# A change to a kernel

A Trainium2 kernel in raw Bass. Each change is traced through the code before it is run; then its result is given, and at the end why.

## The inputs

From the reference program:

~~~python
kernel_name = 'mk_early_fusion_d2_tok_img768_r4_f39c64'
~~~

The reference program's inputs, by name, type and shape:

~~~text
x: float32 [2, 3, 64, 64]
txt: float32 [2, 32, 192]
L0_tok_W0: float32 [64, 48]
L0_tok_b0: float32 [64]
L0_tok_W1: float32 [64, 192]
L0_tok_b1: float32 [64]
L0_tok_W2: float32 [64, 768]
L0_tok_b2: float32 [64]
L0_tok_Wf: float32 [192, 192]
L0_tok_bf: float32 [192]
L0_tok_idx0: int32 [4096]
L0_tok_idx1: int32 [1024]
L0_tok_idx2: int32 [256]
L0_attn_Wq: float32 [192, 192]
L0_attn_Wk: float32 [192, 192]
L0_attn_Wv: float32 [192, 192]
L0_attn_Wo: float32 [192, 192]
L0_ffn_Wg: float32 [3, 192]
L0_ffn_W1: float32 [3, 192, 768]
L0_ffn_b1: float32 [3, 768]
L0_ffn_W2: float32 [3, 768, 192]
L0_ffn_b2: float32 [3, 192]
L1_attn_W_qkv: float32 [192, 576]
L1_attn_b_qkv: float32 [576]
L1_attn_W_proj: float32 [192, 192]
L1_attn_b_proj: float32 [192]
L1_ffn_w1: float32 [192, 96]
L1_ffn_b1: float32 [96]
L1_ffn_w2: float32 [96, 8]
L1_ffn_b2: float32 [8]
L1_ffn_down_w: float32 [8, 192, 256]
L1_ffn_down_b: float32 [8, 256]
L1_ffn_up_w: float32 [8, 256, 192]
L1_ffn_gamma: float32 [192]
L1_ffn_beta: float32 [192]
~~~

## The kernel

This version passes the check below. Parts that the changes do not touch are left out, as marked.

~~~python
from contextlib import ExitStack
import concourse.bass as bass
from concourse import mybir
F32 = mybir.dt.float32
BF16 = mybir.dt.bfloat16
I32 = mybir.dt.int32
U32 = mybir.dt.uint32
ALU = mybir.AluOpType
ACT = mybir.ActivationFunctionType
AX = mybir.AxisListType
NB = 2
P = 128
IMG, TXT = 256, 32
T = IMG + TXT
TP = 3 * P
SIZES = (P, P, TXT)
D = 192
HF = D // 2
NH, HD = 12, 16
HPG = 4
NG = NH // HPG
VW = 32
F0 = 768
NF = F0 // P
E0 = 3
E1, D1 = 8, 256
G1 = 96
TOPK = 115
KEYW = (T, T - P, TXT)
KEYAT = (0, T, 2 * T - P)
CAUSAL = sum(KEYW)
TILES = 2 * NH + NG
SW = T + 2
# ... lines 34 to 42 stand in the diff
PR = 4
PTR = 2 * HPG
LAG = 3
GT = TILES // NG
BATCHES = NB * NG
COUNTS = 3
MARK = COUNTS + 1
PROBS = COUNTS + 2
STAGES = COUNTS + 3
ACT_COUNTS = {1: 7, 2: 9, 3: 7}
POOL_SUBS = (0, 1, 3, 4, 6, 7)
AIM = TOPK - 4
NEAR = 4
START = 0.275
ROOT = float(0x1fbd1df5)
REACH = 120
SLOPE = 111
WORK = 3
def parts_of_group():
    return ((0, HPG), (HPG, HPG), (2 * HPG, 1))
# ... lines 63 to 90 left out
def order():
    out = []
    for word in PLAN.split():
        name, *at = word.split(".")
        if not at:
            out.append((name,))
            continue
        first, _, last = at[-1].partition("-")
        out += [(name, *map(int, at[:-1]), n) for n in range(int(first), int(last or first) + 1)]
    return out
ORDER = order()
def counted_by():
    out, act, dve = {}, 0, 0
    for name, *args in ORDER:
        if name == "tile" and args[1] in ACT_COUNTS:
            i, k, t = args
            act += t < ACT_COUNTS[k]
            dve += t >= ACT_COUNTS[k]
            out[i, k] = (act, dve)
    return out
def tile_heads():
    out = []
    for g in range(NG):
        out += [(g, hh, c) for c in range(2) for hh in range(HPG)]
        out.append((g, None, 2))
    return out
def part_of(t):
    return t // HPG
def plan_banks():
# ... lines 120 to 130 stand in the diff
            if args[0] == 0 and args[1] != 1:
                keys += [("down0", 0, args[1] // 2)]
        elif (name, args[0]) == ("up1", 1):
            keys += [(name, *args, part) for part in range(2)]
        elif name in ("up0", "qk", "token_sum", "spread1", "y_norm", "found", "gate0", "gate1", "logits1", "route0"):
            keys += [(name, *args)]
        elif name == "scores0":
            keys += [("s0", args[0], args[1] * HPG + hh) for hh in range(HPG)]
        elif name == "tile" and args[1] == PROBS and args[2] > 0:
            keys += [("pt", args[0], args[2] - 1)]
        elif name == "drain" and args[1] == GT:
            keys += [("pt", args[0], GT - 1)]
        elif name == "part":
            keys += [("s1", args[0], args[1] + k) for k in range(args[2])]
    return {key: (n % RING, n // RING) for n, key in enumerate(keys)}
def fusion_program(nc, a, out):
    USES = plan_banks()
    COUNTED = counted_by()
    ctx = ExitStack()
    with ctx:
# ... lines 151 to 153 left out
        def sem(*name):
            if name not in sems:
                sems[name] = ctx.enter_context(nc.semaphore("_".join(map(str, name))))
            return sems[name]
# ... lines 158 to 166 left out
        w_qk = [sb(f"w_qk{i}", [P, 2, 2 * NG, P]) for i in range(2)]
        w_v = [sb(f"w_v{i}", [P, 2, D]) for i in range(2)]
        w_o = [sb(f"w_o{i}", [HF, 2, D]) for i in range(2)]
# ... lines 170 to 173 left out
        w_g0 = sb("w_g0", [HF, 2, E0])
        b_up0 = sb("b_up0", [P, NB, NF])
        b_dn0 = sb("b_dn0", [1, NB, D])
        w_g1 = sb("w_g1", [P, 2, G1])
        b_g1 = sb("b_g1", [G1, 1])
        w_l1 = sb("w_l1", [G1, E1])
        b_l1 = sb("b_l1", [1, E1])
        b_z = sb("b_z", [P, E1, 2])
        gamma = sb("gamma", [P, D])
        beta = sb("beta", [P, D])
        pool_sb = sb("score_store", [P, NB, TILES * SW])
        scores = pool_sb[:].rearrange("p b (t n) -> p b t n", t=TILES)
        used = [0, 0]
        def share(b, parts, *shape):
            n = 1
            for k in shape:
                n *= k
            at = used[b]
            used[b] += n
            assert used[b] <= TILES * SW
            letters = "abcd"[0:len(shape)]
            return pool_sb[0:parts, b, at:at + n].rearrange(
# ... lines 196 to 202 stand in the diff
        pixels = share(1, P, PIX, LO)
        iota_lo = share(1, P, 1, LO)
        picked = share(1, P, 3, 2 * PIX * LO).rearrange("p k (a f l) -> p k a f l", a=2, f=PIX)
        used[1] = 0
        w_up0 = share(1, P, 2, F0)
        hid0 = share(1, P, NF, T)
        w_dn0 = share(1, P, NF, D)
        patch0 = share(0, P, 2, 16, NB * 3)
        patch1 = share(0, P, 8, NB * 12)
        patch2 = share(0, P, 2, NB * 48)
        seq0 = share(0, P, 2, NB, 48)
        seq1 = share(0, P, NB, 96)
        seq2 = share(0, P, NB, 96)
        t0 = share(0, 48, 2, NB, P)
        t1 = share(0, 96, NB, 2, 64)
        t2 = share(0, 96, NB, 8, 16)
        o1 = share(0, 64, NB, 64)
        o2 = share(0, 16, NB, 64)
        y_a = share(0, P, 2, NB, P)
        y_b = share(0, 64, 2, NB, P)
        w_tok1 = share(0, 96, 2, 64)
        w_tok2 = share(0, 96, 8, 64)
        w_tok0 = share(0, 48, 64)
        b_f = share(0, P, D)
        wf_a = share(0, P, D)
        wf_b = share(0, 64, D)
        interp1 = share(0, 64, IMG)
        interp2 = share(0, 16, IMG)
        zT = sb("zT", [P, ZG, 2, T])
        used[0] = 0
        w_z = share(0, P, E1, 2, D1)
        w_u = share(0, P, E1, 2, D)
# ... lines 235 to 242 left out
        xT = sb("xT", [P, NB, 2, TP])
        queries = sb("queries", [P, NB, NG, T])
        keys = sb("keys", [P, NB, NG, TP])
# ... lines 246 to 248 left out
        y_sb = sb("y_sb", [P, 2, TP])
# ... lines 250 to 252 left out
        attT = sb("attT", [HF, NB, 2, TP])
# ... lines 254 to 261 left out
        xmean = sb("xmean", [HF, NB, 2])
# ... lines 263 to 283 left out
        ps = sb("ps", [P, PR, TP])
        sq = sb("sq", [P, SQR, CAUSAL])
        psT = sb("psT", [P, PTR, TP])
        gT = sb("gT", [G1, NB, TP])
# ... lines 288 to 299 left out
        banks = ctx.enter_context(nc.psum_tensor("banks", [P, 8, 512], F32))
        y_bank = [banks[:, 5 + i, 0:T] for i in range(2)]
        token_out = [banks[:, 7, 0:2 * D], banks[0:TXT, 5, 0:D]]
        bank_full = [sem("bank_full", k) for k in range(RING)]
        bank_free = [sem("bank_free", k) for k in range(RING)]
        def filled(eng, *key):
            k, n = USES[key]
            eng.wait_ge(bank_full[k], n + 1)
            return banks[:, k, :]
        def emptied(eng, *key):
            k, n = USES[key]
            eng.wait_ge(bank_free[k], n + 1)
        def free_of(*key):
            return bank_free[USES[key][0]]
        def parts_done(n):
            return n // GT * len(parts_of_group()) + part_of(n % GT) + 1
        def outputs_made(eng, n):
            b, e = divmod(n, E1)
            if b == 0:
                eng.wait_ge(sem("out1_ready"), 2 * (e + 1))
# ... lines 320 to 332 stand in the diff
            ("att0", [(w_qk[0][0:HF], "w_qk0"), (w_v[0][0:HF], "w_v0"), (w_o[0], "w_o0"), (mask, "mask")]),
            ("ffn0", [(w_g0, "w_g0")]),
            ("att1", [(w_qk[1][0:HF], "w_qk1"), (w_v[1][0:HF], "w_v1"), (w_o[1], "w_o1"), (b_qk, "b_qk"),
                      (b_v, "b_v"), (b_o, "b_o"), (iota8, "iota8"), (own_rows, "own_rows")]),
            ("ffn1", [(w_g1[0:HF], "w_g1"), (b_g1, "b_g1"), (w_l1, "w_l1"), (b_l1, "b_l1"), (b_z, "b_z"),
                      (gamma, "gamma"), (beta, "beta")]),
        ]
        N_LOADS = {k: 16 * len(v) for k, v in LOADS}
        def loaded(eng, group):
            eng.wait_ge(sem("loaded", group), N_LOADS[group])
        @block.sync
        def _(sp):
            for group, items in LOADS:
                for dst, name in items:
                    sp.dma_start(dst[:], a[name] if isinstance(name, str) else name).then_inc(sem("loaded", group), 16)
                if group == "pixels":
                    sp.wait_ge(sem("resid_zero"), 1)
                    for b in range(NB):
                        sp.dma_start(resid[0:TXT, b, 2, :], a["txt"][b]).then_inc(sem("text_in"), 16)
            for b in range(NB):
# ... lines 353 to 355 left out
                if b:
                    filled(sp, "up0", b - 1, NF - 1)
                for n in range(2):
                    sp.dma_start(w_up0[0:HF, :, n * F0 // 2:(n + 1) * F0 // 2],
# ... lines 360 to 362 left out
                if b:
                    filled(sp, "down0", b - 1, 1)
# ... lines 365 to 368 left out
            for e in range(E1):
                sp.dma_start(w_z[0:HF, e], a["w_z"][:, e]).then_inc(sem("experts_in", e), 16)
# ... lines 371 to 377 left out
        def _(pool):
            pool.memset(resid[:, :, 2, :], 0.0).then_inc(sem("resid_zero"), 1)
            pool.memset(ident[:], 0.0).then_inc(sem("ident"), 1)
            pool.wait_ge(sem("ident"), 1)
            pool.affine_select(out=ident[:], in_=ident[:], compare_op=ALU.not_equal, fill=1.0, base=0,
                               pattern=[[-1, P]], channel_multiplier=1).then_inc(sem("ident"), 1)
            loaded(pool, "idx")
            def gather(dst, src, col, done):
                pool.indirect_dma_start(out=dst, out_offset=None, in_=src,
                                        in_offset=bass.IndirectOffsetOnAxis(ap=idx[:, col:col + 1], axis=0)).then_inc(done, 16)
            for k in range(8):
                gather(patch1[:, k, :], a["x1"], 32 + k, sem("patch1_in"))
            for k in range(2):
                gather(patch2[:, k, :], a["x2"], 40 + k, sem("patch2_in"))
            for gh in range(2):
                for s in range(2 * PICKS[gh], GROUP):
                    gather(patch0[:, gh, s, :], a["x0"], 16 * gh + s, sem("patch0_in", gh))
            pool_steps = [0]
            def step(ins):
                pool_steps[0] += 1
# ... lines 398 to 403 stand in the diff
            step(pool.memset(bracket[:, :, 1, 1, :], float(REACH)))
            step(pool.memset(bracket[:, :, 2, 1, :], -float(REACH)))
            settle()
            def first_guess(i):
                b, g = divmod(i, NG)
                cs = slice(g * GT, (g + 1) * GT)
                emptied(pool, "s1", i, GT - 1)
                emptied(pool, "spread1", b)
                mean = scores[:, b, cs, T]
                w = bracket[:, b, :, 0, cs]
                step(pool.tensor_tensor(w, spread[:, b, cs].unsqueeze(1).to_broadcast([P, 3, GT]),
                                        factor[:].unsqueeze(2).to_broadcast([P, 3, GT]), ALU.mult))
                settle()
                pool.tensor_tensor(w, w, mean.unsqueeze(1).to_broadcast([P, 3, GT]), ALU.add).then_inc(sem("guess_ready", i), 1)
                pool.tensor_scalar(nbias[:, b, cs], smax[:, b, cs], -1.0 / TINY, None, ALU.mult).then_inc(sem("nbias_ready", i), 1)
            def draw_in(i, r):
                b, g = divmod(i, NG)
                cs = slice(g * GT, (g + 1) * GT)
                by_act, by_dve = COUNTED[i, r + 1]
                if by_act:
# ... lines 424 to 446 left out
            def spread_last(b):
                loaded(pool, "att1")
                if b:
                    filled(pool, "spread1", b - 1)
# ... lines 451 to 461 left out
                pool.tensor_tensor(key_var[:], own_rows[:, :, 0].unsqueeze(1).to_broadcast([P, NG, HPG]),
                                   keys[:, b, :, T + 1].unsqueeze(2).to_broadcast([P, NG, HPG]), ALU.mult).then_inc(sem("squares_ready", b), 1)
# ... lines 464 to 487 left out
                    loaded(pool, "ffn1")
                    add_to_residual(beta, 3, b)
                elif name == "tile":
                    i, k, t = args
                    if k == MARK and t in POOL_SUBS:
                        sub(i, t)
                elif name == "leave":
                    i, k = args
                    if k == 0:
                        first_guess(i)
                    elif k in ACT_COUNTS:
                        draw_in(i, k - 1)
                elif name == "finish":
                    deviation(4, *args)
        @block.scalar
        def _(act):
            def out_of(ins, *key):
                ins.then_inc(free_of(*key), 1)
            def image():
                act.wait_ge(sem("ones_set"), 1)
# ... lines 508 to 513 stand in the diff
                    pt = filled(act, "t0", gh)
                    out_of(act.activation(t0[:, gh, :, :].rearrange("p b n -> p (b n)"), pt[0:48, 0:NB * P], ACT.Copy), "t0", gh)
                    for b in range(NB):
                        py = filled(act, "y", gh, b)
                        act.activation(y_a[:, gh, b, :], py[:, 0:P], ACT.Identity, bias=b_tok01[:, 0:1]).then_inc(sem("y_a_ready"), 1)
                        out_of(act.activation(y_b[:, gh, b, :], py[0:64, P:2 * P], ACT.Identity, bias=b_tok2[:, 0:1]), "y", gh, b)
            def half_out(dst, name, i, b):
                p = filled(act, name, i, b, 0)
                out_of(act.activation(dst[0:HF, b, 0, :], p[0:HF, 0:TP], ACT.Copy), name, i, b, 0)
            def qk_out(i, b, j):
                if j // NG == i:
                    return
                p = filled(act, "qk", i, b, j)
                if i == 0:
                    ins = act.activation(keys[:, b, j - NG, 0:T], p[:, 0:T], ACT.Copy)
                else:
                    act.wait_ge(sem("b_q_ready"), 1)
                    ins = act.activation(queries[:, b, j, :], p[:, 0:T], ACT.Identity, scale=0.25 * TINY, bias=b_q[:, j:j + 1])
                out_of(ins, "qk", i, b, j)
            def square(b, h):
                n = b * NH + h
                p = filled(act, "s0", b, h)
                if n >= SQR:
                    act.wait_ge(sem("sq_used"), (n - SQR) // HPG + 1)
                out_of(act.activation(sq[:, n % SQR, :], p[:, 0:CAUSAL], ACT.Square, scale=0.25, bias=ones_col[:, 0:1]), "s0", b, h)
# ... lines 539 to 542 left out
            def hidden0(b, f):
                if f == 0:
                    act.wait_ge(sem("up_bias_in", b), 16)
                    if b:
                        filled(act, "down0", b - 1, 1)
                p = filled(act, "up0", b, f)
                out_of(act.activation(hid0[:, f, :], p[:, 0:T], ACT.Gelu, bias=b_up0[:, b, f:f + 1]), "up0", b, f)
            def exp_tile(i, t):
# ... lines 551 to 553 left out
                at = (i % NG) * GT + t
                act.activation(es[:, n % PR, :], scores[:, b, at, 0:T], ACT.Exp, scale=1.0 / TINY,
                               bias=nbias[:, b, at:at + 1]).then_inc(sem("es_ready"), 1)
            def turn_tile(i, t):
                n = i * GT + t
                p = filled(act, "pt", i, t)
                if n >= PTR:
                    act.wait_ge(sem("psT_used"), parts_done(n - PTR))
                out_of(act.activation(psT[:, n % PTR, :], p[:, 0:TP], ACT.Copy), "pt", i, t)
            def y_copy(i, b, g):
# ... lines 564 to 568 left out
                if n:
                    filled(act, "y_norm", i, *divmod(n - 1, NG))
                act.activation(y_sb[:, i, 0:T], y_bank[i], ACT.Copy).then_inc(sem("y_copied", i), 1)
            signs_made = [0]
            def sign_tile(i, t):
                n, b, at = signs_made[0], i // NG, (i % NG) * GT + t
                if n >= 2:
                    act.wait_ge(sem("act_counted"), n - 1)
                act.activation(signs[:, n % 2, :], scores[:, b, at, 0:T], ACT.Sign, scale=-1.0, bias=bracket[:, b, 0, 0, at:at + 1],
                               accum_out=bracket[:, b, 0, 1, at:at + 1]).then_inc(sem("act_counted"), 1)
                signs_made[0] += 1
            def gate1(b):
                p = filled(act, "gate1", b)
                out_of(act.activation(gT[:, b, 0:T], p[0:G1, 0:T], ACT.Gelu, bias=b_g1[:, 0:1]), "gate1", b)
# ... lines 583 to 585 left out
            def hidden1(b, e):
                n = b * E1 + e
                for c in range(2):
                    p = filled(act, "z", b, e, c)
                    if n >= ZG:
                        outputs_made(act, n - ZG)
                    out_of(act.activation(zT[:, n % ZG, c, :], p[:, 0:T], ACT.Gelu, bias=b_z[:, e, c:c + 1]), "z", b, e, c)
            for name, *args in ORDER:
                if name == "image":
                    image()
                elif name == "turn":
                    half_out(xT, "turn", *args)
# ... lines 598 to 624 left out
                        sign_tile(i, t)
                elif name == "drain":
                    i, t = args
                    if t - 2 < GT:
                        turn_tile(i, t - 2)
                elif name == "gate1":
                    gate1(*args)
                elif name == "route1":
                    exp_logits(*args)
                elif name == "z":
                    hidden1(*args)
        @block.tensor
        def _(pe):
            def bank(*key):
                k, n = USES[key]
                if n:
                    pe.wait_ge(bank_free[k], n)
                return banks[:, k, :]
            def full(mm, *key):
                mm.then_inc(bank_full[USES[key][0]], 1)
# ... lines 645 to 658 stand in the diff
                for b in range(NB):
                    mm = pe.transpose(p[0:96, b * P:(b + 1) * P], seq1[:, b, :], ident[:])
                full(mm, "t1")
                pe.wait_ge(sem("seq2_ready"), 1)
                p = bank("t2")
# ... lines 664 to 670 stand in the diff
                for b in range(NB):
                    for k in range(2):
                        mm = pe.matmul(p[0:64, b * 64:b * 64 + 64], t1[:, b, k, :], w_tok1[:, k, :], start=(k == 0), stop=(k == 1))
                full(mm, "o1")
                emptied(pe, "t2")
                p = bank("o2")
                for b in range(NB):
                    for k in range(8):
# ... lines 679 to 692 stand in the diff
                for b in range(NB):
                    mm = pe.transpose(p[0:48, b * P:(b + 1) * P], seq0[:, gh, b, :], ident[:])
                full(mm, "t0", gh)
            def levels(gh):
                half = slice(gh * P, gh * P + P)
                emptied(pe, "t0", gh)
                for b in range(NB):
                    p = bank("y", gh, b)
                    pe.matmul(p[0:64, 0:P], w_tok0[:], t0[:, gh, b, :], start=True, stop=True)
                    pe.matmul(p[64:128, 0:P], o1[:, b, :], interp1[:, half], start=True, stop=True)
                    full(pe.matmul(p[0:64, P:2 * P], o2[:, b, :], interp2[:, half], start=True, stop=True), "y", gh, b)
            def fuse(gh):
                for b in range(NB):
                    p = bank("h", gh, b)
                    emptied(pe, "y", gh, b)
                    pe.matmul(p[:, 0:D], y_a[:, gh, b, :], wf_a[:], start=True, stop=False)
                    full(pe.matmul(p[:, 0:D], y_b[:, gh, b, :], wf_b[:], start=False, stop=True), "h", gh, b)
            def turn(src, name, i, b):
                for kc in range(2):
                    p = bank(name, i, b, kc)
                    for c in range(3):
                        mm = pe.transpose(p[0:HF, c * P:(c + 1) * P], src[:, b, c, kc * HF:(kc + 1) * HF], ident[:])
# ... lines 715 to 718 left out
            def token_sum(i, b):
                pe.wait_ge(sem("xhat_ready", i, b), 3)
                p = bank("token_sum", i, b)
                for kc in range(2):
                    for c in range(3):
                        n = SIZES[c]
                        mm = pe.matmul(p[0:HF, kc:kc + 1], xhat[0:n, b, c, kc * HF:(kc + 1) * HF], ones_col[0:n, :],
                                       start=(c == 0), stop=(c == 2))
                full(mm, "token_sum", i, b)
            def qk_step(i, b, j):
# ... lines 729 to 731 left out
                for kc in range(2):
                    mm = pe.matmul(p[:, 0:T], w_qk[i][:, kc, j, :], xT[:, b, kc, 0:T], start=(kc == 0), stop=(kc == 1))
                full(mm, "qk", i, b, j)
            def tokens_by(name, i, b, srcT, weights):
                for part in range(2):
                    p = bank(name, i, b, part)
                    for c in ((0, 1), (2,))[part]:
                        m = SIZES[c]
                        at = D * (c % 2)
                        for kc in range(2):
                            mm = pe.matmul(p[0:m, at:at + D], srcT[:, b, kc, c * P:c * P + m], weights[i][:, kc, :],
                                           start=(kc == 0), stop=(kc == 1))
                    full(mm, name, i, b, part)
            def values_in(i, b):
                loaded(pe, f"att{i}")
                turned(2 * i, b)
                tokens_by("v", i, b, xT, w_v)
            def proj(i, b):
                for kc in range(2):
                    emptied(pe, "turn_att", i, b, kc)
# ... lines 752 to 758 stand in the diff
                for c in range(3):
                    for hh, p in heads:
                        r = 32 * hh
                        mm = pe.matmul(p[:, KEYAT[c]:KEYAT[c] + KEYW[c]], keys[r:r + 32, b, g, c * P:(c + 1) * P],
                                       queries[r:r + 32, b, g, c * P:T], start=True, stop=True, tile_position=(r, 0))
                        if c == 2:
                            full(mm, "s0", b, g * HPG + hh)
            def values0(b, g):
                if g == 0:
                    for part in range(2):
                        emptied(pe, "v", 0, b, part)
                n = (b * NG + g) * HPG
                if n:
                    pe.wait_ge(sem("y_copied", 0), n // HPG)
                pe.wait_ge(sem("pm_ready"), n + HPG)
                for kc in range(3):
                    for hh in range(HPG):
                        r = VW * hh
                        mm = pe.matmul(y_bank[0][r:r + VW, kc * P:T], vals[:, b, kc, g * HPG + hh, :],
                                       sq[:, (n + hh) % SQR, KEYAT[kc]:KEYAT[kc] + KEYW[kc]],
# ... lines 779 to 797 left out
            def up0(b, f):
# ... lines 799 to 803 left out
                for kc in range(2):
                    mm = pe.matmul(p[:, 0:T], w_up0[:, kc, f * P:(f + 1) * P], xT[:, b, kc, 0:T], start=(kc == 0), stop=(kc == 1))
                full(mm, "up0", b, f)
            def down0(b, c):
# ... lines 808 to 813 left out
                part, m, at = c // 2, SIZES[c], D * (c % 2)
                p = token_out[part] if b else bank("down0", b, part)
                for f in range(NF):
                    pe.matmul(p[0:m, at:at + D], hid0[:, f, c * P:c * P + m], w_dn0[:, f, :], start=(f == 0), stop=False)
                mm = pe.matmul(p[0:m, at:at + D], ones_row[:, 0:m], b_dn0[:, b, :], start=False, stop=True)
# ... lines 819 to 824 left out
            def scores1(i, first, count):
# ... lines 826 to 830 left out
                if count == 1:
                    pe.wait_ge(sem("last_ready", b), g + 1)
                    p = bank("s1", i, first)
                    mm = pe.matmul(p[:, 0:T + 1], last_queries[:, b, g, :, :].rearrange("p h n -> p (h n)"), keys[:, b, g, 0:T + 1],
# ... lines 835 to 837 left out
                at = part_of(first) * P
                for hh in range(HPG):
                    r = 32 * hh
                    p = bank("s1", i, first + hh)
                    mm = pe.matmul(p[:, 0:T + 1], queries[r:r + 32, b, g, at:at + P], keys[r:r + 32, b, g, 0:T + 1],
                                   start=True, stop=True, tile_position=(r, 0))
                    full(mm, "s1", i, first + hh)
            def spread1(b):
                pe.wait_ge(sem("squares_ready", b), 1)
                p = bank("spread1", b)
                for g in range(NG):
                    at = g * GT
                    for c in range(2):
                        pe.matmul(p[:, at + c * HPG:at + (c + 1) * HPG], squares[:, g, c * P:(c + 1) * P], key_var[:, g, :], start=True, stop=True)
                    mm = pe.matmul(p[:, at + 2 * HPG:at + GT], last_squares[:, g, :], keys[:, b, g, T + 1:T + 2], start=True, stop=True)
# ... lines 853 to 883 left out
            def gate1(b):
# ... lines 885 to 887 left out
                for kc in range(2):
                    mm = pe.matmul(p[0:G1, 0:T], w_g1[:, kc, :], xT[:, b, kc, 0:T], start=(kc == 0), stop=(kc == 1))
# ... lines 890 to 897 left out
            def z_step(b, e):
                pe.wait_ge(sem("experts_in", e), 32)
                for f in range(2):
                    p = bank("z", b, e, f)
                    for kc in range(2):
                        mm = pe.matmul(p[:, 0:T], w_z[:, e, kc, f * P:(f + 1) * P], xT[:, b, kc, 0:T], start=(kc == 0), stop=(kc == 1))
                    full(mm, "z", b, e, f)
            def up1(b, e):
# ... lines 906 to 910 left out
                for part in range(2):
                    p = bank("up1", b, e, part) if b else token_out[part]
                    for c in ((0, 1), (2,))[part]:
                        m = SIZES[c]
                        at = D * (c % 2)
                        for f in range(2):
                            mm = pe.matmul(p[0:m, at:at + D], zT[:, n % ZG, f, c * P:c * P + m], w_u[:, e, f, :],
# ... lines 918 to 976 left out
                    gate1(*args)
                elif name == "logits1":
                    logits1(*args)
                elif name == "z":
                    z_step(*args)
                elif name == "up1":
                    up1(*args)
        @block.vector
        def _(dve):
            steps = [0]
            def step(ins):
                steps[0] += 1
                ins.then_inc(sem("dve_step"), 1)
            def settle():
                dve.wait_ge(sem("dve_step"), steps[0])
            def out_of(ins, *key):
                ins.then_inc(free_of(*key), 1)
            dve.memset(ones_row[:], 1.0)
            dve.memset(ones_col[:], 1.0).then_inc(sem("ones_set"), 1)
            dve.memset(vals[:], 1.0).then_inc(sem("vals_set"), 1)
# ... lines 997 to 1008 stand in the diff
            def sum_pixels(gh, start, stop):
                for j in range(start, stop + 1):
                    if j < stop:
                        p = filled(dve, "pair", gh, j)
                        if j < start + 3:
                            settle()
                        else:
                            dve.wait_ge(sem("dve_step"), steps[0] - 1)
                        out_of(dve.tensor_tensor(picked[:, j % 3], p[:, 0:2 * PIX * LO].rearrange("p (k f l) -> p k f l", k=2, f=PIX),
                                                 low_is[:, gh * GROUP + 2 * j:gh * GROUP + 2 * j + 2].unsqueeze(2).to_broadcast([P, 2, PIX, LO]),
                                                 ALU.mult), "pair", gh, j)
                    if j > start:
                        emptied(dve, "pair", gh, j - 1)
                        step(dve.tensor_reduce(patch0[:, gh, 2 * j - 2:2 * j, :], picked[:, (j - 1) % 3], AX.X, ALU.add))
            def image():
                loaded(dve, "pixels")
                loaded(dve, "idx")
                step(dve.tensor_scalar(low, idx[:, 0:2 * GROUP], LO - 1, None, ALU.bitwise_and))
                settle()
                step(dve.tensor_tensor(low_is, low.unsqueeze(2).to_broadcast([P, 2 * GROUP, LO]),
# ... lines 1029 to 1049 stand in the diff
            def tokens_out(gh, b):
                p = filled(dve, "h", gh, b)
                out_of(dve.tensor_tensor(resid[:, b, gh, :], p[:, 0:D], b_f[:], ALU.add), "h", gh, b)
            def choose(n):
                start, stop = row_parts[n]
                dve.wait_ge(sem("near_ready"), n + 1)
                dve.tensor_scalar(chosen[:, start:stop], near[:, start:stop], (LO / 2) ** 2, None, ALU.is_lt).then_inc(sem("chosen_ready"), 1)
            def order_pixels(gh):
                if PICKS[gh] < GROUP // 2:
                    dve.wait_ge(sem("patch0_in", gh), 16 * (GROUP - 2 * PICKS[gh]))
                settle()
                by_sequence(seq0[:, gh, :, :], patch0[:, gh, :, :], 3, sem("seq0_ready"))
            def moments_of(i, b):
                settle()
                for c in range(3):
                    dve.bn_aggr(moments[:, b, c, :], stats[:, b, c, :]).then_inc(sem("moments_ready", i, b), 1)
            def stats_step(i, b):
                if i == 0:
                    dve.wait_ge(sem("text_in"), 32)
                    emptied(dve, "h", 0, b)
                    for c in (2, 0):
# ... lines 1071 to 1090 left out
            def half_out(dst, name, i, b):
                p = filled(dve, name, i, b, 1)
                out_of(dve.tensor_copy(dst[0:HF, b, 1, :], p[0:HF, 0:TP]), name, i, b, 1)
            def means(i, b):
                p = filled(dve, "token_sum", i, b)
                out_of(dve.tensor_scalar(xmean[:, b, :], p[0:HF, 0:2], 1.0 / T, None, ALU.mult), "token_sum", i, b)
            def qk_out(i, b, j):
                if j // NG != i:
                    return
                p = filled(dve, "qk", i, b, j)
                if i == 0:
                    out_of(dve.tensor_copy(queries[:, b, j, :], p[:, 0:T]), "qk", i, b, j)
                    return
                g = j - NG
                out_of(dve.tensor_scalar(keys[:, b, g, 0:T], p[:, 0:T], b_qk[:, j:j + 1], None, ALU.add), "qk", i, b, j)
                emptied(dve, "qk", i, b, j)
                step(dve.bn_stats(stats[:, b, g, :], keys[:, b, g, 0:T]))
                settle()
                dve.bn_aggr(keys[:, b, g, T:T + 2], stats[:, b, g, :]).then_inc(sem("key_stats", b), 1)
            def spread1(b):
                p = filled(dve, "spread1", b)
                out_of(dve.tensor_scalar(spread[:, b, :].bitcast(I32), p[:, 0:TILES].bitcast(I32), 0.5, ROOT, ALU.mult, ALU.add), "spread1", b)
# ... lines 1113 to 1117 left out
            def values(i, b):
                p = filled(dve, "v", i, b, 0)
# ... lines 1120 to 1122 left out
                if i == 0:
                    out_of(dve.tensor_copy(v, y), "v", i, b, 0)
                else:
                    dve.tensor_tensor(v[:, 0], y[:, 0], bias, ALU.add)
                    out_of(dve.tensor_tensor(v[:, 1], y[:, 1], bias, ALU.add), "v", i, b, 0)
                p = filled(dve, "v", i, b, 1)
                v = vals[0:TXT, b, 2, :, 0:HD]
                y = p[0:TXT, 0:D].rearrange("p (h w) -> p h w", h=NH)
                if i == 0:
                    out_of(dve.tensor_copy(v, y), "v", i, b, 1)
                else:
                    out_of(dve.tensor_tensor(v, y, bias[0:TXT], ALU.add), "v", i, b, 1)
            def normalize(i, b, g):
                p = filled(dve, "y_norm", i, b, g)
                y = p[:, 0:TP].rearrange("p (c h w) -> p c h w", c=3, h=HPG)
# ... lines 1138 to 1141 left out
                ins = dve.tensor_tensor(att[:, b, :, g * HPG * HD:(g + 1) * HPG * HD].rearrange("p c (h w) -> p c h w", h=HPG),
                                        y[:, :, :, 0:HD], rden[:, i, :, :].unsqueeze(3).to_broadcast([P, 3, HPG, HD]), ALU.mult)
                out_of(ins, "y_norm", i, b, g)
            def add_projection(i, b):
                if i == 1:
                    dve.wait_ge(sem("resid_plus", 2, b), 1)
                p = filled(dve, "proj", i, b, 0)
                r = resid[:, b, 0:2, :].rearrange("p c n -> p (c n)")
                out_of(dve.tensor_tensor(r, p[:, 0:2 * D], r, ALU.add), "proj", i, b, 0)
                p = filled(dve, "proj", i, b, 1)
                r = resid[0:TXT, b, 2, :]
                out_of(dve.tensor_tensor(r, p[0:TXT, 0:D], r, ALU.add), "proj", i, b, 1)
            def route0(b):
                p = filled(dve, "route0", b)
                out_of(dve.tensor_copy(lg0[:, b, 0:E0], p[0:1, 0:E0]), "route0", b)
# ... lines 1157 to 1162 left out
            def gate0(b):
                dve.wait_ge(sem("sum0_ready", b), 1)
                dve.reciprocal(wt0[:, b:b + 1], sum0[:, b:b + 1]).then_inc(sem("wt0_ready", b), 1)
                p = filled(dve, "gate0", b)
                out_of(dve.tensor_copy(wcol0[:, b:b + 1], p[:, 0:1]), "gate0", b)
            def add_expert0(b):
                emptied(dve, "gate0", b)
                for part in range(2):
# ... lines 1171 to 1174 left out
                    else:
                        p = filled(dve, "down0", b, part)
                    r = resid[0:m, b, 0:2, :] if part == 0 else resid[0:m, b, 2:3, :]
                    r = r.rearrange("p c n -> p (c n)")
                    ins = dve.scalar_tensor_tensor(r, p[0:m, 0:D * (2 - part)], wcol0[0:m, b:b + 1], r, ALU.mult, ALU.add)
                    if b:
                        ins.then_inc(sem("down_added"), 1)
                    else:
                        out_of(ins, "down0", b, part)
            def pick_exactly(b, g):
                rounds = (TOPK + 7) // 8
                with dve.Fori(0, GT) as t:
# ... lines 1187 to 1197 left out
                    at = (TOPK - 1) % 8
                    dve.tensor_copy(thr[:, b, g * GT:(g + 1) * GT][:, bass.ds(t, 1)], top8[:, at:at + 1]).then_inc(sem("pick_step"), 1)
# ... lines 1200 to 1202 left out
            def row_max(i, t):
                b, at = divmod(i * GT + t, TILES)
                p = filled(dve, "s1", i, t)
                out_of(dve.tensor_scalar(scores[:, b, at, 0:T + 1], p[:, 0:T + 1], 1.0, None, ALU.mult, ALU.max,
                                         accum_out=smax[:, b, at:at + 1]), "s1", i, t)
# ... lines 1208 to 1219 left out
            def count_into(marks, i, t):
                b, at = divmod(i * GT + t, TILES)
                return dve.tensor_scalar(marks, tile_row(i, t), bracket[:, b, 0, 0, at:at + 1], -AIM,
                                         ALU.is_ge, ALU.add, accum_out=bracket[:, b, 0, 1, at:at + 1])
# ... lines 1224 to 1251 left out
            def copy_hits(i):
                p = filled(dve, "found", i)
                out_of(dve.tensor_copy(all_hits[:], p[0:1, 0:1]), "found", i)
# ... lines 1255 to 1259 left out
            def mask_tile(i, t):
                n = i * GT + t
                at = n % TILES
                dve.wait_ge(sem("es_ready"), n + 1)
                if n >= PR:
                    filled(dve, "pt", *divmod(n - PR, GT))
                dve.scalar_tensor_tensor(ps[:, n % PR, 0:T], tile_row(i, t), thr[:, i // NG, at:at + 1], es[:, n % PR, :],
# ... lines 1267 to 1274 left out
            def logits1(b):
                p = filled(dve, "logits1", b)
# ... lines 1277 to 1279 left out
                out_of(dve.tensor_tensor(lg1[:, b, :, :], pl, max1[:, b, :].unsqueeze(2).to_broadcast([P, 3, E1]), ALU.subtract), "logits1", b)
# ... lines 1281 to 1308 left out
            def add_expert1(b, e):
                if e:
                    sums_there(b, e - 1)
                def add(c, p):
                    m, at = SIZES[c], D * (c % 2)
                    return dve.scalar_tensor_tensor(acc[0:m, b, c, :], p[0:m, at:at + D], w1[0:m, b, c, e:e + 1],
                                                    acc[0:m, b, c, :], ALU.mult, ALU.add)
                for part in range(2):
                    if b:
                        p = filled(dve, "up1", b, e, part)
# ... lines 1319 to 1324 left out
                    if b:
                        out_of(ins, "up1", b, e, part)
# ... lines 1327 to 1349 left out
            for name, *args in ORDER:
# ... lines 1351 to 1363 left out
                elif name == "turn":
                    half_out(xT, "turn", *args)
                elif name == "token_sum":
                    means(*args)
                    if args[1] == 0:
                        dve.memset(scores[HF:P, 0, :, T + 1:SW], 0.0).then_inc(sem("gaps_set"), 1)
# ... lines 1370 to 1397 left out
                elif name == "part":
                    i, first, rows = args
                    for t in range(first, first + rows):
# ... lines 1401 to 1433 left out
def kernel(x, txt, L0_tok_W0, L0_tok_b0, L0_tok_W1, L0_tok_b1, L0_tok_W2, L0_tok_b2, L0_tok_Wf, L0_tok_bf,
# ... lines 1435 to 1444 left out
    def halves(w):
        return w.reshape(2, HF, -1).transpose(1, 0, 2)
# ... lines 1447 to 1459 left out
    def qk_weights(wq, wk):
        return np.concatenate([halves(heads(wq)), halves(heads(wk))], axis=2).reshape(HF, 2, 2 * NG, P)
    tri = (np.arange(T)[None, :] >= np.arange(P)[:, None]).astype(np.float32)
    qkv_w, qkv_b = L1_attn_W_qkv, L1_attn_b_qkv
    arrays = {
# ... lines 1465 to 1469 left out
        "rows": np.broadcast_to(np.concatenate([
            L0_tok_idx0.reshape(2, P, GROUP)[gh, :, 0:2 * PICKS[gh]].T.reshape(PICKS[gh], 2 * P) for gh in range(2)]), (P, sum(PICKS), 2 * P)),
# ... lines 1472 to 1488 left out
        "w_up0": L0_ffn_W1.reshape(E0, 2, HF, F0).transpose(0, 2, 1, 3),
        "b_up0": L0_ffn_b1.reshape(E0, NF, P).transpose(0, 2, 1),
        "w_dn0": L0_ffn_W2.reshape(E0, NF, P, D).transpose(0, 2, 1, 3), "b_dn0": L0_ffn_b2,
        "w_g1": halves(L1_ffn_w1), "b_g1": L1_ffn_b1[:, None], "w_l1": L1_ffn_w2, "b_l1": L1_ffn_b2[None, :],
        "w_z": L1_ffn_down_w.reshape(E1, 2, HF, D1).transpose(2, 0, 1, 3),
# ... lines 1494 to 1504 left out
~~~

## The check

Each version is built for the chip and then run in the instruction-level simulator with its race detector on. The run must end, and the outputs must be finite and agree with the reference within bounds. A version can fail by a data race, a semaphore race, a deadlock, NaN or inf, wrong values, a read of memory that it has not written, or a refusal by the build. The simulator fills memory that was never written with NaN and refuses most reads of bytes that still belong to an earlier tile.

## Change 1, to the kernel above

~~~diff
--- before.py
+++ after.py
@@ -34,9 +34,9 @@
 GROUP = 16
 LO = 32
 PIX = NB * 3
-PICKS = (7, 3)
-EARLY = 7
-HALFWAY = 7
+PICKS = (7, 5)
+BEFORE = 2
+ROW_PARTS = (0, 2, 4, 8, 12)
 TINY = 2.0 ** -40
 RING = 5
 SQR = 2 * HPG
@@ -120,11 +120,10 @@
     keys = []
     for name, *args in ORDER:
         if name == "image":
-            keys += [("pair", 0, j) for j in range(EARLY)] + [("t1",), ("t2",)]
-            keys += [("pair", 0, j) for j in range(EARLY, PICKS[0])] + [("o1",), ("o2",), ("t0", 0)]
-            keys += [("pair", 1, j) for j in range(PICKS[1])]
-            keys += [("y", 0, b) for b in range(NB)] + [("t0", 1)] + [("h", 0, b) for b in range(NB)]
-            keys += [(name, 1, b) for name in ("y", "h") for b in range(NB)]
+            keys += [("pair", 0, j) for j in range(PICKS[0])] + [("pair", 1, j) for j in range(BEFORE)]
+            keys += [("t1",), ("t2",)] + [("pair", 1, j) for j in range(BEFORE, PICKS[1])]
+            keys += [("o1",), ("o2",), ("t0", 0)] + [(name, 0, b) for name in ("y", "h") for b in range(NB)]
+            keys += [("t0", 1)] + [(name, 1, b) for name in ("y", "h") for b in range(NB)]
         elif name in ("turn", "turn_att", "v", "proj", "z"):
             keys += [(name, *args, part) for part in range(2)]
         elif name == "down0":
@@ -196,7 +195,7 @@
                 f"p ({' '.join(letters)}) -> p {' '.join(letters)}", **dict(zip(letters, shape)))
         picks = sum(PICKS)
         rows = share(1, P, picks, 2 * P).bitcast(I32)
-        near = share(1, P, picks, 2 * P)
+        near = rows.bitcast(F32)
         chosen = near
         low = share(1, P, 2 * GROUP).bitcast(I32)
         low_is = share(1, P, 2 * GROUP, LO)
@@ -320,13 +319,14 @@
             else:
                 filled(eng, "up1", b, e, 1)
         block = ctx.enter_context(nc.Block())
-        row_parts = ((0, 2), (2, HALFWAY), (HALFWAY, picks))
+        row_parts = list(zip(ROW_PARTS, ROW_PARTS[1:]))
         LOADS = [
             ("idx", [(idx, "idx")]),
             ("rows0", [(mid, "mid"), (rows[:, 0:2], a["rows"][:, 0:2])]),
             ("pixels", [(iota_lo[:, 0, :], "iota_lo"), (pixels, "pixels")]),
-            ("rows1", [(rows[:, 2:HALFWAY], a["rows"][:, 2:HALFWAY])]),
-            ("rows2", [(rows[:, HALFWAY:picks], a["rows"][:, HALFWAY:picks])]),
+            ("rows1", [(rows[:, 2:4], a["rows"][:, 2:4])]),
+            ("rows2", [(rows[:, 4:8], a["rows"][:, 4:8])]),
+            ("rows3", [(rows[:, 8:picks], a["rows"][:, 8:picks])]),
             ("tok", [(w_tok1, "w_tok1"), (w_tok2, "w_tok2"), (w_tok0, "w_tok0"), (interp1, "interp1"),
                      (interp2, "interp2"), (b_tok01, "b_tok01"), (b_tok2, "b_tok2"), (wf_a, "wf_a"),
                      (wf_b, "wf_b"), (b_f, "b_f")]),
@@ -398,6 +398,11 @@
                 ins.then_inc(sem("pool_step"), 1)
             def settle():
                 pool.wait_ge(sem("pool_step"), pool_steps[0])
+            pads_set = 0
+            for pad in (keys[:, :, :, T:TP], xT[HF:P], w_qk[0][HF:P], w_v[0][HF:P], w_qk[1][HF:P], w_v[1][HF:P], w_g1[HF:P]):
+                pool.memset(pad, 0.0).then_inc(sem("pads_set"), 1)
+                pads_set += 1
+                pool.wait_ge(sem("pads_set"), pads_set)
             step(pool.memset(half[:], 0.5))
             for n, z in enumerate((0.0, -REACH / SLOPE, REACH / SLOPE)):
                 step(pool.memset(factor[:, n:n + 1], START + z))
@@ -508,6 +513,12 @@
                 for n, (start, stop) in enumerate(row_parts):
                     loaded(act, f"rows{n}")
                     act.activation(near[:, start:stop], rows[:, start:stop], ACT.Square, bias=mid[:]).then_inc(sem("near_ready"), 1)
+                p = filled(act, "t1")
+                out_of(act.activation(t1.rearrange("p b k n -> p (b k n)"), p[0:96, 0:NB * P], ACT.Copy), "t1")
+                p = filled(act, "t2")
+                out_of(act.activation(t2.rearrange("p b k n -> p (b k n)"), p[0:96, 0:NB * P], ACT.Copy), "t2")
+                p = filled(act, "o1")
+                out_of(act.activation(o1.rearrange("p b n -> p (b n)"), p[0:64, 0:NB * 64], ACT.Copy), "o1")
                 p = filled(act, "o2")
                 out_of(act.activation(o2.rearrange("p b n -> p (b n)"), p[0:16, 0:NB * 64], ACT.Copy), "o2")
                 for gh in range(2):
@@ -645,14 +656,15 @@
             def pick_pixels(gh, start, stop):
                 for j in range(start, stop):
                     n = gh * PICKS[0] + j
-                    pe.wait_ge(sem("chosen_ready"), 1 + (n >= 2) + (n >= HALFWAY))
+                    pe.wait_ge(sem("chosen_ready"), len([at for at in ROW_PARTS[:-1] if at <= n]))
                     p = bank("pair", gh, j)
                     for k in range(2):
                         mm = pe.matmul(p[:, k * PIX * LO:(k + 1) * PIX * LO], chosen[:, n, k * P:(k + 1) * P], pixels.rearrange("p f l -> p (f l)"),
                                        start=True, stop=True)
                     full(mm, "pair", gh, j)
             def image():
-                pick_pixels(0, 0, EARLY)
+                pick_pixels(0, 0, PICKS[0])
+                pick_pixels(1, 0, BEFORE)
                 pe.wait_ge(sem("ident"), 2)
                 pe.wait_ge(sem("seq1_ready"), 1)
                 p = bank("t1")
@@ -664,7 +676,7 @@
                 for b in range(NB):
                     mm = pe.transpose(p[0:96, b * P:(b + 1) * P], seq2[:, b, :], ident[:])
                 full(mm, "t2")
-                pick_pixels(0, EARLY, PICKS[0])
+                pick_pixels(1, BEFORE, PICKS[1])
                 loaded(pe, "tok")
                 emptied(pe, "t1")
                 p = bank("o1")
@@ -679,14 +691,14 @@
                         mm = pe.matmul(p[0:16, b * 64:b * 64 + 64], t2[:, b, k, :], w_tok2[:, k, :], start=(k == 0), stop=(k == 7))
                 full(mm, "o2")
                 turn_pixels(0)
-                pick_pixels(1, 0, PICKS[1])
                 emptied(pe, "o1")
                 emptied(pe, "o2")
                 levels(0)
+                fuse(0)
                 turn_pixels(1)
-                fuse(0)
                 levels(1)
                 fuse(1)
+                pe.wait_ge(sem("pads_set"), 7)
             def turn_pixels(gh):
                 pe.wait_ge(sem("seq0_ready"), gh + 1)
                 p = bank("t0", gh)
@@ -752,7 +764,6 @@
                 tokens_by("proj", i, b, attT, w_o)
             def scores0(b, g):
                 if g == 0:
-                    pe.wait_ge(sem("pads_set"), 1)
                     for j in range(2 * NG):
                         emptied(pe, "qk", 0, b, j)
                 heads = [(hh, bank("s0", b, g * HPG + hh)) for hh in range(HPG)]
@@ -997,12 +1008,6 @@
             dve.memset(y_sb[:, :, T:TP], 1.0)
             dve.memset(ps[:, :, T:TP], 0.0)
             dve.memset(gT[:, :, T:TP], 0.0)
-            dve.memset(xT[HF:P], 0.0)
-            for i in range(2):
-                dve.memset(w_qk[i][HF:P], 0.0)
-                dve.memset(w_v[i][HF:P], 0.0)
-            dve.memset(w_g1[HF:P], 0.0)
-            dve.memset(keys[:, :, :, T:TP], 0.0).then_inc(sem("pads_set"), 1)
             dve.memset(lg0[:], -3e38).then_inc(sem("lg0_set"), 1)
             def by_sequence(dst, src, f, done):
                 dve.tensor_copy(dst.rearrange("p b (k f) -> p k b f", f=f), src.rearrange("p k (b f) -> p k b f", b=NB)).then_inc(done, 1)
@@ -1029,21 +1034,18 @@
                                        iota_lo.to_broadcast([P, 2 * GROUP, LO]), ALU.is_equal))
                 choose(0)
                 choose(1)
-                sum_pixels(0, 0, EARLY)
+                sum_pixels(0, 0, 2)
                 choose(2)
+                sum_pixels(0, 2, 4)
+                choose(3)
+                sum_pixels(0, 4, PICKS[0])
+                sum_pixels(1, 0, BEFORE)
                 dve.wait_ge(sem("patch1_in"), 128)
                 by_sequence(seq1, patch1, 12, sem("seq1_ready"))
                 dve.wait_ge(sem("patch2_in"), 32)
                 by_sequence(seq2, patch2, 48, sem("seq2_ready"))
-                p = filled(dve, "t1")
-                out_of(dve.tensor_copy(t1.rearrange("p b k n -> p (b k n)"), p[0:96, 0:NB * P]), "t1")
-                p = filled(dve, "t2")
-                out_of(dve.tensor_copy(t2.rearrange("p b k n -> p (b k n)"), p[0:96, 0:NB * P]), "t2")
-                sum_pixels(0, EARLY, PICKS[0])
+                sum_pixels(1, BEFORE, PICKS[1])
                 order_pixels(0)
-                p = filled(dve, "o1")
-                out_of(dve.tensor_copy(o1.rearrange("p b n -> p (b n)"), p[0:64, 0:NB * 64]), "o1")
-                sum_pixels(1, 0, PICKS[1])
                 order_pixels(1)
                 for b in range(NB):
                     tokens_out(0, b)
~~~

### Trace

1. Hunks, in order.
- Constants: `PICKS` (7, 3)→(7, 5); `BEFORE = 2`; `ROW_PARTS = (0, 2, 4, 8, 12)`; `EARLY` and `HALFWAY` go.
- `plan_banks`: image keys reordered over the five ring banks.
- `near = rows.bitcast(F32)`: one buffer fewer in pool half 1, later offsets move.
- `row_parts` and `LOADS`: four row groups, new semaphore `loaded rows3`.
- Pool: seven pad memsets, each raising `pads_set`.
- ACT `image`: copies t1, t2 and o1 out of PSUM.
- PE: new `chosen_ready` count, new pick/fuse order, wait `pads_set >= 7` at the end of `image`; the wait in `scores0` goes.
- DVE: pad memsets and three copies go; `choose` and `sum_pixels` split differently.

2. Picks and gathers. `picks` = 12. For half 0 the gathers are s = 14, 15; for half 1, s = 10..15. `order_pixels` waits for 16*(16-14) = 32 and 16*(16-10) = 96, the full totals. The host builds `rows` from the same `PICKS`, giving [P, 12, 256]. Half 1 sums write slots 0..9 of `patch0` and gathers write 10..15, so all 16 slots are written once.

3. Ring order. Keys: pair0 0-6 are n = 0-6; pair1 0-1 are 7-8; t1 9; t2 10; pair1 2-4 are 11-13; o1 14; o2 15; t0,0 16; y0 17-18; h0 19-20; t0,1 21; y1 22-23; h1 24-25. PE issues picks 0..6, picks 7 and 8, t1, t2, picks 9..11, o1, o2, `turn_pixels(0)`, `levels(0)`, `fuse(0)`, `turn_pixels(1)`, `levels(1)`, `fuse(1)`. The two lists agree. The image uses 26 keys where it used 24, so later keys move by two banks; does a later wait depend on the phase? Each key waits only for the key five before it, whatever the bank number. `scores0` takes four consecutive keys, hence four distinct banks for its four row tiles, and the fixed banks are 5 to 7, outside the ring.

4. `chosen_ready`. `len([at for at in ROW_PARTS[:-1] if at <= n])` gives 1 for n = 0, 1; 2 for n = 2, 3; 3 for n = 4..7; 4 for n = 8..11. DVE order: choose 0, choose 1, sum pairs 0-1, choose 2, sum 2-3, choose 3, sum 4-6, sum half 1 pairs 0-1. Does a sum need a choose that comes after it? Pairs 2-3 need count 2 (raised earlier), pairs 4-6 need 3, n = 8 needs 4 (choose 3 is past). ACT makes all four `near` parts before anything else, and its row loads wait on nothing but `resid_zero`, which opens the Pool queue. No cycle here.

5. Later part of the image. t1 (bank 4) needs pair0,4 freed; t2 (bank 0) needs keys 0 and 5; both are summed before `seq1_ready`. Keys 11, 12, 13 need keys 6, 7, 8, freed by `sum_pixels(0, 4, 7)` and `sum_pixels(1, 0, 2)`. o1 needs t1 freed, and o2 needs t2 freed, now by ACT, which reaches them after the last `near`. ACT then waits t1, t2, o1, o2, t0, y in exactly PE's fill order. h0,0 (key 19, bank 4) needs o1 freed; h0,1 needs o2 freed; t0,1 (21) needs t0,0; y1 (22, 23) needs y0; h1 (24, 25) needs h0, freed by `tokens_out(0, b)` on DVE, whose earlier work ends with `order_pixels(1)`. `fuse(0)` waits only for y0, which ACT empties before it waits for t0,1. No cycle.

6. Semaphore mixing: ACT and DVE both raise `bank_free`. Bank 4 gets key 4 from DVE, key 9 from ACT, 14 from ACT, 19 from DVE. Key 9 is filled only after count 1, key 14 only after count 2. A threshold therefore has one possible history. `pads_set` is raised by Pool alone, each increment followed by a wait.

7. `sum_pixels` over three `picked` slots. Call (0, 4, 7): j = 4, 5, 6 are all below start+3, so each settles fully before overwriting its slot. Call (1, 2, 5) likewise. No call is longer than three, so the `steps[0] - 1` branch is never taken. The reduce waits `emptied` for its multiply, so the same-engine read-after-write has the semaphore that the Trainium skill's VectorE page asks for.

8. In-place square. `act.activation(near[...], rows[...], ACT.Square, bias=mid[:])` reads int32 and writes fp32 at identical addresses, 4 bytes each, element by element. Could a load or a choose touch these bytes at the same time? The parts 0:2, 2:4, 4:8, 8:12 are disjoint, each load is waited in full, and `choose(n)` waits `near_ready` n+1. The DVE compare was already in place; its input and output coincide exactly, not partly shifted.

9. Pool half 1 layout, in elements: rows 0-3072, low to 3104, low_is to 4128, pixels to 4320, iota to 4352, picked to 5504, below 27*290 = 7830. The later `w_up0` is 0-1536, `hid0` to 3264, `w_dn0` to 4416. So `w_dn0` now covers low_is, pixels and part of picked, which it did not cover before. Can its DMA overtake the last multiply of pair 1,4? The waits of that DMA are in omitted lines. The printed names point to a chosen expert: `a["w_up0"]` has a leading `E0`, while `b_up0` and `b_dn0` hold one set per batch, after `route0`. Such a choice needs logits that follow attention and so the whole image. `hid0` is written by ACT after `filled(act, "up0", b, f)`. This closes by inference, not by a printed wait.

10. Stale contents. `w_up0[:, kc, ...]` is read on 128 partitions but loaded on 96. Partitions 96..127 now hold 0 or 1 from `chosen`, written over all 128 partitions; times the zeros of `xT[HF:P]` this adds nothing. No NaN enters.

11. Pads on Pool. `keys[..., T:TP]`, `xT[HF:P]`, `w_qk`, `w_v` and `w_g1` are all SBUF, with start partition 0 or 96: legal for Pool memset. The loads of weights write partitions 0..95 only. Is there a reader before all seven? PE's image reads none of them, and `pe.wait_ge(sem("pads_set"), 7)` precedes the first qk, v, gate and score matmul. The DVE write `keys[:, b, g, T:T + 2]` of layer 1 follows `filled` from PE, hence follows the same wait. Pool reaches the memsets after `loaded(pool, "idx")` and gathers that wait on nothing from PE.

12. Remaining DVE memsets (`y_sb`, `ps`, `gT` pads) lose the increment behind them. PE still waits for much later DVE increments such as `chosen_ready` and `bank_free`. The Trainium skill's PSUM page calls the VectorE queue strict FIFO, so those memsets precede the increments.

13. New ACT copies: t1 from 96 partitions × 256, t2 the same, o1 64 × 128, PSUM to SBUF, within one bank and legal. PE reads each result only after `emptied` on t1, t2, o1.

14. Weighing. Nothing printed fails. The riskiest access is the aliased `w_dn0` load over low_is and picked, resting on the expert choice; next come the pads, closed by `pe.wait_ge(sem("pads_set"), 7)`. The forecast is a pass.

Verdict before the run: it passes the check (chance of passing: 86 in 100).

### Result

The version passed the check.

## Why change 1 passed

A near version failed with a data race:

~~~text
RaceCondition: Serialization hazard (Pool instruction with Q7 core 6 writing SBUF partitions 96-111 then Pool instruction with Q7 core 0 writing SBUF partitions 96-111): the earlier instruction is Pool instruction #27 and engine Pool is only synchronized with Pool instructions through #6 when the current instruction issues; two Q7 cores both reading, or both writing, the same 16 SBUF partitions at the same time can corrupt data and hang the Pool engine (seen on trn2 hardware). Make the Pool engine wait for the earlier instruction's completion before it issues the current one.
Earlier instruction:
[cut]
~~~

From that version to this one:

~~~diff
--- before.py
+++ after.py
@@ -399,10 +399,9 @@
             def settle():
                 pool.wait_ge(sem("pool_step"), pool_steps[0])
-            pool.memset(keys[:, :, :, T:TP], 0.0)
-            pool.memset(xT[HF:P], 0.0)
-            for i in range(2):
-                pool.memset(w_qk[i][HF:P], 0.0)
-                pool.memset(w_v[i][HF:P], 0.0)
-            pool.memset(w_g1[HF:P], 0.0).then_inc(sem("pads_set"), 1)
+            pads_set = 0
+            for pad in (keys[:, :, :, T:TP], xT[HF:P], w_qk[0][HF:P], w_v[0][HF:P], w_qk[1][HF:P], w_v[1][HF:P], w_g1[HF:P]):
+                pool.memset(pad, 0.0).then_inc(sem("pads_set"), 1)
+                pads_set += 1
+                pool.wait_ge(sem("pads_set"), pads_set)
             step(pool.memset(half[:], 0.5))
             for n, z in enumerate((0.0, -REACH / SLOPE, REACH / SLOPE)):
@@ -700,5 +699,5 @@
                 levels(1)
                 fuse(1)
-                pe.wait_ge(sem("pads_set"), 1)
+                pe.wait_ge(sem("pads_set"), 7)
             def turn_pixels(gh):
                 pe.wait_ge(sem("seq0_ready"), gh + 1)
~~~

The likeliest break was between the new Pool memsets. `keys[:, :, :, T:TP]` starts at partition 0, so Q7 core 6 writes partitions 96-111. `xT[HF:P]` starts at 96, and cores are counted from the operand's start partition, so core 0 writes 96-111. With nothing between them, both cores can write those partitions at once.

`pool.wait_ge(sem("pads_set"), pads_set)` inside the loop makes Pool wait for each memset before it issues the next. It also separates the last pad, `w_g1[HF:P]`, from the `half` memset that follows.

The near version had only one increment on `pads_set`, on the `w_g1` memset, and no Pool wait between the pad memsets. Its message names core 6 then core 0 on 96-111, with Pool synchronized only through #6 while the earlier instruction is #27. That pair is likely the `keys` and `xT` memsets; the message does not name the buffers. The rule comes from the message. The Trainium skill's GPSIMD page gives the neighbouring case, a Pool read of what another core has just written.

`pe.wait_ge(sem("pads_set"), 7)` matches the seven increments and orders the PE reads, and what waits on PE after them, but not one Pool memset against another. Before the change these pads were `dve.memset` calls, which involve no Q7 core.

On a chip. No chip run of this version is shown, and a pass in the simulator leaves that open.

The trace in hindsight. The forecast was right. The real risk was not examined, however. Step 6 notes "each increment followed by a wait", but only to show a single history for the semaphore. Step 11 checks start partitions 0 or 96 for legality and PE ordering, without asking which core writes 96-111. Step 14 credits the pads to the PE wait, which cannot order two Pool memsets. Step 9 rests on left-out lines and an inference about the expert choice; the pass shows no fault there in the simulator. Step 12 leans on queue order, and the VectorE page warns that even the pipe emptying is no data-visibility fence. Its ordering raised no report either.

To carry over. When memsets move to Pool, compare the start partitions of neighbouring Pool operands that cover the same partitions. Where the starts give those 16 partitions to different Q7 cores, look for a Pool wait on the earlier instruction, since a wait on the consuming engine does not order them.
